# Two-layer decoder with cross-attention, ternary feed-forward blocks and a recurrence

A Trainium2 kernel in raw Bass, and a series of changes to it. Each change is traced through the code, then its result is given.

The kernel takes 32 tiles of 128 tokens through software pipelines, each a generator that `yield CUT` divides into stages. `run` emits slots, first unrolled, then in an `nc.Fori` loop, then as closing slots; slot m = 4r + j gives each stage the tile m - stage - delay, and the turns of a slot, each running its tile's next segment, are taken in the order of the yielded places. Each step increments a semaphore kept per engine and per `u`, each DMA one of its own by 16, and `Tile.wait` turns a mark and a distance `back` into a count; with an integer `r`, a wait whose target round lies outside 0 to 7 is dropped. In `cross_attention` a mate pipe, the cross pipe `pd` and, in layer 0, a quantising pipe run together. PSUM banks 0 to 2 hold scores, banks 4 to 6 the turned probabilities; `bank(3)` is shared by `pd` and the quantiser, `bank(7)` by `pd` and its mate.

## The inputs

The reference program's inputs, by name, type and shape:

~~~text
x: float32 [4, 1024, 256]
ctx_768: float32 [4, 77, 192]
L0_attn_w_attn: float32 [256, 768]
L0_attn_b_attn: float32 [768]
L0_attn_la_attn: float32 [256, 16]
L0_attn_lb_attn: float32 [16, 768]
L0_attn_w_proj: float32 [256, 256]
L0_attn_b_proj: float32 [256]
L0_attn_la_proj: float32 [256, 16]
L0_attn_lb_proj: float32 [16, 256]
L0_attn_kv_scale: float32 []
L0_attn_kv_zero_point: float32 []
L0_xattn_Wq: float32 [256, 256]
L0_xattn_bq: float32 [256]
L0_xattn_Wk: float32 [192, 256]
L0_xattn_bk: float32 [256]
L0_xattn_Wv: float32 [192, 256]
L0_xattn_bv: float32 [256]
L0_xattn_Wo: float32 [256, 256]
L0_xattn_bo: float32 [256]
L0_ffn_w1: float32 [1024, 256]
L0_ffn_conv_w: float32 [1024, 1, 3]
L0_ffn_conv_b: float32 [1024]
L0_ffn_w2: float32 [256, 1024]
L1_attn_A: float32 [64]
L1_attn_B_w: float32 [64, 256]
L1_attn_B_b: float32 [64]
L1_attn_C_w: float32 [256, 64]
L1_attn_C_b: float32 [256]
L1_attn_D_w: float32 [256, 256]
L1_attn_D_b: float32 [256]
L1_xattn_Wq: float32 [256, 1024]
L1_xattn_Wk: float32 [192, 1024]
L1_xattn_Wv: float32 [192, 1024]
L1_xattn_Wo: float32 [1024, 256]
L1_xattn_bo: float32 [256]
L1_ffn_ln1_g: float32 [256]
L1_ffn_ln1_b: float32 [256]
L1_ffn_w1: float32 [1024, 256]
L1_ffn_b1: float32 [1024]
L1_ffn_ln2_g: float32 [1024]
L1_ffn_ln2_b: float32 [1024]
L1_ffn_w2: float32 [256, 1024]
L1_ffn_b2: float32 [256]
~~~

## The kernel

This version passes the check below. Parts that the changes do not touch are left out, as marked.

~~~python
from contextlib import ExitStack
import numpy as np
import concourse.bass as bass
from concourse import mybir
from concourse.alu_op_type import AluOpType as ALU
F32 = mybir.dt.float32
BF16 = mybir.dt.bfloat16
ACT = mybir.ActivationFunctionType
AX = mybir.AxisListType
B, S, D = 4, 1024, 256
P = 128
NT = B * S // P
NC = S // P
KD = D // P
H0, DH0 = 16, 16
NCTX, DC = 77, 192
HID = 1024
KH = HID // P
STATE = 64
RANK = 16
LORA_SCALE = 2.0
SC = H0 * NCTX
VR, VN = 112, SC // 112
BANK = 512
MAGIC = 1.5 * 2.0 ** 23
EPS = 1e-5
NEG = -1e30
CROSS = 2
QUANT = 4
AT_TURN, AT_MATE, AT_X, AT_SCORES, AT_MATE_MM, AT_Q, AT_OUT, AT_QUANT, AT_PRODUCT = (
    0.02, 0.10, 0.16, 0.24, 0.32, 0.40, 0.56, 0.80, 0.90)
CUT = "cut"
OWN = None
class Tile:
    def __init__(self, pipe, r, u):
        self.pipe, self.r, self.u = pipe, r, u
        self.live, self.waited, self.count = False, {}, {}
        self.steps = pipe.phase(self)
    def advance(self):
        return next(self.steps, CUT)
    def enter(self, stage):
        for _ in range(stage):
            while self.advance() is not CUT:
                pass
        self.live = True
        return self
    def wait(self, eng, mark, back=0, pipe=None):
        p = pipe or self.pipe
        back = p.nbuf if back is OWN else back
        u = (self.u - back) % p.nbuf
        shift = (self.u - back) // p.nbuf
        if isinstance(self.r, int) and not 0 <= self.r + shift < NT // p.nbuf:
            return
        producer, k = p.marks[mark]
        if producer is None:
            eng.wait_ge(p.dma_sem(mark, u), (self.r + shift) * 16 + 16)
            return
        key = (eng.engine, producer, back, p.name)
        if self.waited.get(key, 0) >= k:
            return
        self.waited[key] = k
        eng.wait_ge(p.sem(producer, u), (self.r + shift) * p.per_tile[producer] + k)
    def waits(self, eng, waits):
        for w in waits:
            self.wait(eng, *(w if isinstance(w, tuple) else (w,)))
    def __call__(self, eng, waits, mark, emit, bare=False):
        self.count[eng.engine] = self.count.get(eng.engine, 0) + 1
        p = self.pipe
        if self.live:
            self.waits(eng, waits)
            if bare:
                eng.sem_inc(p.waits_done, 1)
            emit().then_inc(p.sem(eng.engine, self.u), 1)
        else:
            p.marks[mark] = (eng.engine, self.count[eng.engine])
    def dma(self, eng, waits, mark, out, in_):
        if self.live:
            self.waits(eng, waits)
            eng.dma_start(out(), in_()).then_inc(self.pipe.dma_sem(mark, self.u), 16)
        else:
            self.pipe.marks[mark] = (None, 0)
class Pipe:
# ... lines 83 to 101 left out
    def sem(self, producer, u):
        if (producer, u) not in self.sems:
            self.sems[producer, u] = self.nc.alloc_semaphore(f"{self.name}_{str(producer).split('.')[-1]}_{u}")
        return self.sems[producer, u]
    def dma_sem(self, mark, u):
        return self.sem("dma_" + mark, u)
def run(nc, n_tiles, pipes, first=2):
    nb = pipes[0][0].nbuf
    last = max(delay + len(p.places) for p, delay in pipes) - 1
    assert first * nb >= last
    def slot(r, j):
        turns = []
        for p, delay in pipes:
            assert p.nbuf == nb and len(p.places) <= nb
            for stage, places in enumerate(p.places):
                shift, u = divmod(j - stage - delay, nb)
                if isinstance(r, int) and not 0 <= (r + shift) * nb + u < n_tiles:
                    continue
                tile = Tile(p, r + shift, u).enter(stage)
                turns += [(at, -stage - delay, tile) for at in places]
        for *_, tile in sorted(turns, key=lambda x: x[:2]):
            tile.advance()
    n = n_tiles // nb
    for r in range(first):
        for j in range(nb):
            slot(r, j)
    with nc.Fori(first, n) as r:
        for j in range(nb):
            slot(r, j)
    for j in range(last):
        slot(n, j)
class Chain:
    def __init__(self, nc, ctx):
        self.nc, self.ctx, self.sems, self.count = nc, ctx, {}, {}
        self.last = []
    def sem(self, who):
        if who not in self.sems:
            self.sems[who] = self.ctx.enter_context(self.nc.semaphore("step_" + str(who).split(".")[-1]))
            self.count[who] = 0
        return self.sems[who]
    def wait(self, eng, after):
        for who, value in self.last if after is None else after:
            eng.wait_ge(self.sems[who], value)
    def step(self, eng, emit, after=None):
        self.wait(eng, after)
        emit().then_inc(self.sem(eng.engine), 1)
        self.count[eng.engine] += 1
        self.last = [(eng.engine, self.count[eng.engine])]
        return self.last
    def dma(self, eng, *pairs, after=None):
        self.wait(eng, after)
        for out, in_ in pairs:
            eng.dma_start(out, in_).then_inc(self.sem("loads"), 16)
            self.count["loads"] += 16
        self.last = [("loads", self.count["loads"])]
        return self.last
    def all(self):
        return list(self.count.items())
def decoder(nc, A, out):
    V, G, C, T, SP = nc.vector, nc.gpsimd, nc.scalar, nc.tensor, nc.sync
    top = ExitStack()
    with top:
        def sb(ctx, name, shape, dt=F32):
            return ctx.enter_context(nc.sbuf_tensor(name, shape, dt))
        def four(ctx, name, shape, dt=F32, n=4):
            return [sb(ctx, f"{name}{u}", shape, dt) for u in range(n)] * (4 // n)
        PS = top.enter_context(nc.psum_tensor("PS", [P, 8 * BANK], F32))
        def bank(i, n=1):
            return PS[:, i * BANK:(i + n) * BANK]
        X = sb(top, "X", [P, NT, D])
# ... lines 172 to 177 left out
        def token_row(t):
            return t.u * S + t.r * P
        def cut(at, size):
            return slice(at, at + size) if isinstance(at, int) else bass.ds(at, size)
        def tile_of_x(t):
            return X[:, cut(4 * t.r + t.u, 1), :].rearrange("p a d -> p (a d)")
        chain = Chain(nc, top)
        st, dma = chain.step, chain.dma
        def barrier():
            chain.wait(SP, chain.all())
            nc.all_engine_barrier()
            chain.last = []
        def row(name, lo=0, n=None):
            a = A[name]
            return (a if n is None else a[lo:lo + n]).partition_broadcast(P)
# ... lines 193 to 198 left out
        def norm_buffers(ctx, name):
            return [dict(six=sb(ctx, f"{name}_six{u}", [P, 2, 6]), mv=sb(ctx, f"{name}_mv{u}", [P, 2]),
                         ve=sb(ctx, f"{name}_ve{u}", [P, 1]), rstd=sb(ctx, f"{name}_rstd{u}", [P, 1]))
                    for u in range(4)]
        def norm(t, nb, tag, waits, src, dst, war=(), at=None):
            w = src.shape[-1]
            for h in range(-(-w // BANK)):
                n = min(BANK, w)
                yield at and at[0]
                t(V, waits if h == 0 else [], f"{tag}_stats",
                  lambda: V.bn_stats(nb["six"][:, h, :], src[:, h * n:(h + 1) * n]))
            k = -(-w // BANK)
            yield
            t(V, [f"{tag}_stats"], f"{tag}_aggr",
              lambda: V.bn_aggr(nb["mv"][:, :], nb["six"][:, 0:k, :].rearrange("p a b -> p (a b)")), bare=True)
            yield
            t(V, [f"{tag}_aggr"], f"{tag}_ve",
              lambda: V.tensor_scalar(nb["ve"][:, :], nb["mv"][:, 1:2], EPS, None, ALU.add))
            yield
            t(G, [f"{tag}_ve"], f"{tag}_rstd",
              lambda: G.tensor_tensor(nb["rstd"][:, :], nb["ve"][:, :], neghalf[:, :], ALU.pow))
            yield at and at[1]
            t(V, [f"{tag}_rstd", *war], tag,
              lambda: V.tensor_scalar(dst, src, nb["mv"][:, 0:1], nb["rstd"][:, :], ALU.subtract, ALU.mult))
        def transposes(src, dst, n):
            idm = identb if src.dtype == BF16 else ident
            for i in range(n):
                last = T.transpose(dst[:, i * P:(i + 1) * P], src[:, i * P:(i + 1) * P], idm[:, :])
            return last
        W = S + 2
# ... lines 229 to 236 left out
        Q = q_region[:, :].rearrange("p (t d) -> p t d", d=D)
        O = Q
        qkv = ExitStack()
        K = sb(qkv, "K", [P, NT, D], BF16)
# ... lines 241 to 276 left out
        def pair_view(store, t):
            b, c = t.u, t.r
            v = store[:, :, :].rearrange("p (b h) (c d) -> p b h c d", b=B, d=32)
            return v[:, b:b + 1, :, cut(c, 1), :].rearrange("p b h c d -> p (b h) (c d)")
        def a_tile(t):
# ... lines 282 to 290 left out
            def products():
                for c, m in ((0, BANK), (BANK, D)):
                    for k in range(KD):
                        last = T.matmul(acc[:, c:c + m], xT[u][:, k * P:(k + 1) * P], wqkv[:, k, c:c + m],
                                        start=k == 0, stop=k == KD - 1)
                return last
# ... lines 297 to 323 left out
            yield
        def finish(pipe, *stores):
            for mark in stores:
                for u in range(pipe.nbuf):
                    SP.wait_ge(pipe.dma_sem(mark, u), 16 * (NT // pipe.nbuf))
            nc.all_engine_barrier()
            nc.clear_and_free_semaphores(list(pipe.sems.values()))
            nc.all_engine_barrier()
# ... lines 332 to 341 left out
        QE = four(ph, "QE", [P, NC, 2, 64], BF16, n=2)
        KE = four(ph, "KE", [P, NC, 2, 64], BF16, n=2)
        KT = four(ph, "KT", [P, S], BF16)
        QT1 = four(ph, "QT1", [P, S], BF16, n=2)
        QT2 = four(ph, "QT2", [P, S], BF16, n=2)
        MX = four(ph, "MX", [P, 2, 12], n=2)
        nm, n1 = four(ph, "nm", [P, NC, 2], n=2), four(ph, "n1", [P, NC, 2], n=2)
        PT = [sb(ph, f"PT{i}", [P, BANK]) for i in range(4)]
        OT = four(ph, "OT", [P, S], n=2)
# ... lines 351 to 367 left out
        BY_QUERY = [[(3, 0, 4, 3)], [(4, 0, 4, 4)], [(5, 0, 4, 5)], [(6, 0, 4, 6)], [(7, 0, 4, 7)], [(7, 4, 4, 11)],
                    [(0, 0, 1, 0), (6, 4, 3, 10)], [(1, 0, 2, 1), (5, 4, 2, 9)], [(2, 0, 3, 2), (4, 4, 1, 8)]]
        BY_KEY = [[(0, 4, 4)], [(0, 0, 4)], [(1, 4, 4)], [(2, 4, 4)], [(3, 4, 4)], [(4, 4, 4)],
                  [(1, 1, 3), (7, 7, 1)], [(2, 2, 2), (6, 6, 2)], [(3, 3, 1), (5, 5, 3)]]
        NB = len(BY_KEY)
        def flat(x):
            return x.rearrange("p c h d -> p (c h d)")
        def b_tile(t):
# ... lines 376 to 494 left out
            t(V, ["b_out"], "b_off",
              lambda: V.tensor_scalar(ost[u][:, :, :], ost[u][:, :, :], kvs[:, 3:4], None, ALU.add))
            t.dma(SP, ["b_off"], "b_ost", lambda: O[:, cut(idx, 1), :].rearrange("p a d -> p (a d)"),
                  lambda: ost[u][:, :, :].rearrange("p c d -> p (c d)"))
            yield
        pb = Pipe(nc, top, "attn", b_tile)
        run(nc, NT, [(pb, 0)])
        finish(pb, "b_ost")
        ph.close()
        qkv.close()
        def projection(ph):
            xs, oc, oT = four(ph, "c_xs", [P, D], n=2), four(ph, "oc", [P, D], n=2), four(ph, "oT", [P, D], n=2)
            y = xn = xs
            nb = norm_buffers(ph, "nC")
            def c_tile(t):
                u = t.u
                t.dma(SP, [("c_tr", 2)], "c_o", lambda: oc[u][:, :].rearrange("p (h d) -> p h d", d=32), lambda: pair_view(O, t))
                t.dma(SP, [("c_st", 2)], "c_x", lambda: xs[u][:, :], lambda: x_rows[cut(token_row(t), P), :])
                yield 0.5
                t(G, ["c_x"], "c_xb", lambda: G.tensor_tensor(xs[u][:, :], xs[u][:, :], bp[:, :], ALU.add))
                yield CUT
                yield AT_MATE
                if t.live:
                    t.wait(T, "d_y", CROSS + 3, t.pipe.mate)
                t(T, ["c_o", ("mate_y", 1)], "c_tr", lambda: transposes(oc[u], bank(7), KD))
                t(C, ["c_tr", ("c_mm", 2)], "c_oT", lambda: C.copy(oT[u][:, :], bank(7)[:, 0:D]))
                def products():
                    for k in range(KD):
                        last = T.matmul(bank(7)[:, 0:D], oT[u][:, k * P:(k + 1) * P], wp[:, k, :],
                                        start=k == 0, stop=k == KD - 1)
                    return last
                yield AT_MATE_MM
                t(T, ["c_oT"], "c_mm", products)
                t(V, ["c_mm", "c_xb"], "mate_y", lambda: V.tensor_add(y[u][:, :], bank(7)[:, 0:D], xs[u][:, :]))
                yield from norm(t, nb[u], "c_xn", ["mate_y"], y[u][:, :], xn[u][:, :], at=(0.5, 0.7))
                t.dma(SP, ["c_xn"], "c_st", lambda: tile_of_x(t), lambda: xn[u][:, :])
                yield 1.0
            return Pipe(nc, top, "proj", c_tile), "c_st"
        def cross_attention(layer, mate, after=None):
            L = f"L{layer}_xattn_"
            narrow = layer == 0
            dh = 16 if narrow else 64
            nblk, hb = H0 * dh // P, P // dh
            wdt = hb * NCTX
            inner = H0 * dh
            meets = [(i, j) for i in range(VN) for j in range(nblk) if j * wdt < (i + 1) * VR and (j + 1) * wdt > i * VR]
            ph = ExitStack()
            bo = sb(ph, L + "bo", [P, D])
            hm = sb(ph, L + "hm", [P, hb])
            bcol = sb(ph, L + "bcol", [P, 3, nblk])
            if narrow:
                KX = sb(ph, L + "KX", [P, nblk, B, wdt])
                VB = sb(ph, L + "VB", [VR, len(meets), B, P])
                wq = sb(ph, L + "wq", [P, KD, inner])
                wo = sb(ph, L + "wo", [P, nblk, D])
            else:
                M = sb(ph, L + "M", [P, KD, B, SC])
                VW = sb(ph, L + "VW", [VR, VN, B, D])
            pre = ExitStack()
            if not narrow:
                wo = take(nblk, D)
            ctxT = sb(pre, L + "ctxT", [P, 2, B * NCTX])
# ... lines 557 to 561 left out
            if not narrow:
                wq = sb(pre_k, L + "wq", [P, KD, inner])
                wqT = sb(pre_k, L + "wqT", [P, KD, inner])
                KX = sb(pre_k, L + "KX", [P, nblk, wdt])
            def rows_of(name):
                return [A[L + name][k * P:k * P + n, :] for k, n in cw]
            dma(SP, (ctx_s[:, :, :], A["ctx_768"].rearrange("b k c -> k b c")),
                *((wk[0:n, k, :], src) for (k, n), src in zip(cw, rows_of("Wk"))),
                (wq[:, :, :], A[L + "Wq"].rearrange("(k p) n -> p k n", p=P)),
                (wo[:, :, :], A[L + "Wo"].rearrange("(k p) n -> p k n", p=P)), (bo[:, :], row(L + "bo")))
            if narrow:
                with nc.allow_non_contiguous_dma("three bias vectors"):
                    loads = dma(SP, *((bcol[:, i, :], A[L + n].rearrange("(k p) -> p k", p=P))
# ... lines 575 to 584 left out
            def turn_ctx():
                for k, n in cw:
                    for b in range(B):
                        last = T.transpose(bank(k)[0:n, b * NCTX:(b + 1) * NCTX], ctx_s[:, b, k * P:k * P + n],
                                           ident[0:NCTX, 0:NCTX])
                return last
# ... lines 591 to 596 left out
                    def products():
                        for k, n in cw:
                            last = T.matmul(bank(j)[:, 0:B * NCTX], w_[0:n, k, j * P:(j + 1) * P], ctxT[0:n, k, :],
                                            start=k == 0, stop=k == 1)
                        return last
# ... lines 602 to 605 left out
            def expand(dst, b, after, j0=0, j1=nblk):
                n = j1 - j0
                return st(V, lambda: V.tensor_mul(
                    dst.rearrange("p j (h k) -> p j h k", h=hb),
                    kT[:, j0:j1, b * NCTX:(b + 1) * NCTX].unsqueeze(2).broadcast_to([P, n, hb, NCTX]),
                    hm[:, :].unsqueeze(1).unsqueeze(3).broadcast_to([P, n, hb, NCTX])), after=after)
# ... lines 612 to 617 left out
                def turn_w(k):
                    for j in range(nblk):
                        last = T.transpose(bank(2 * k, 2)[:, j * P:(j + 1) * P], wq[:, k, j * P:(j + 1) * P], ident[:, :])
                    return last
# ... lines 622 to 638 left out
                        def spread():
                            copy = V.tensor_copy if eng is V else C.copy
                            copy(M[:, k, b, 0:6 * wdt].rearrange("p (a n) -> p a n", a=2),
                                 bank(4 * k, 2).rearrange("p (a n) -> p a n", a=2)[:, :, 0:3 * wdt])
                            return copy(M[:, k, b, 6 * wdt:], bank(4 * k + 2)[:, 0:2 * wdt])
# ... lines 644 to 660 left out
            for b in range(B):
                for h, eng in ((0, V), (1, C)):
# ... lines 663 to 672 left out
                    def v_products():
# ... lines 674 to 680 left out
                        return last
                    used[h] = st(T, turn_v if narrow else v_products, after=expanded + free[h])
                    copy = V.tensor_copy if eng is V else C.copy
                    first, n, w_ = (mine[0][0], len(mine), P) if narrow else (6 * h, min(6, VN - 6 * h), D)
                    dst = VB if narrow else VW
                    src = PS[0:VR, 4 * h * BANK:4 * h * BANK + n * w_].rearrange("p (a b) -> p a b", b=w_)
                    free[h] = st(eng, lambda: copy(dst[:, first:first + n, b, :], src), after=used[h])
            barrier()
            pre.close()
            xs, xT = four(ph, L + "xs", [P, D], n=2), four(ph, L + "xT", [P, D], n=2)
            xb = four(ph, L + "xb", [P, D])
            s = four(ph, L + "s", [P, SC])
            mx, den = four(ph, L + "mx", [P, H0]), four(ph, L + "den", [P, H0])
            pT = four(ph, L + "pT", [VR, VN * P], n=2)
            y = xn = xb
            nb = norm_buffers(ph, L + "n")
            if narrow:
                qT, oT = four(ph, L + "qT", [P, D], n=2), four(ph, L + "oT", [P, D], n=2)
            mate_pipe, mate_store = mate(ph)
            def by_head(a):
                return a.rearrange("p (h k) -> p h k", h=H0)
            def over_keys(a):
                return a[:, :].unsqueeze(2).broadcast_to([P, H0, NCTX])
            def d_tile(t):
                u = t.u
                if t.live:
                    t.wait(SP, mate_store, 0, mate_pipe)
                t.dma(SP, [("d_tr", 2), ("d_xb", 2)], "d_x", lambda: xs[u][:, :], lambda: tile_of_x(t))
                yield AT_X
                if t.live and after:
                    t.wait(T, "e_rsb", QUANT + 2, pa)
                t(T, ["d_x", ("d_qT" if narrow else "d_xT", 1)], "d_tr", lambda: transposes(xs[u], bank(3), KD))
                t(C, ["d_tr", ("d_q" if narrow else "d_sc", 2)], "d_xT", lambda: C.copy(xT[u][:, :], bank(3)[:, 0:D]))
                if narrow:
                    def q_products():
                        for j in range(nblk):
                            for k in range(KD):
                                last = T.matmul(bank(3)[:, j * P:(j + 1) * P], wq[:, k, j * P:(j + 1) * P],
                                                xT[u][:, k * P:(k + 1) * P], start=k == 0, stop=k == KD - 1)
                        return last
                    yield AT_Q
                    t(T, ["d_xT"], "d_q", q_products)
                    def with_bias():
                        for j in range(nblk):
                            last = C.activation(qT[u][:, j * P:(j + 1) * P], bank(3)[:, j * P:(j + 1) * P], ACT.Identity,
                                                bias=bcol[:, 0, j:j + 1], scale=1.0)
                        return last
                    t(C, ["d_q", ("d_sc", 2)], "d_qT", with_bias)
                yield 0.7
                t(G, ["d_x", ("d_st", OWN)], "d_xb", lambda: G.tensor_tensor(xb[u][:, :], xs[u][:, :], bo[:, :], ALU.add))
                yield CUT
                ps = PS[:, 0:SC]
                def products():
                    for c in range(0, SC, BANK):
                        end = min(c + BANK, SC)
                        if narrow:
                            for j in range(nblk):
                                a, z = max(c, j * wdt), min(end, (j + 1) * wdt)
                                if a < z:
                                    last = T.matmul(ps[:, a:z], qT[u][:, j * P:(j + 1) * P],
                                                    KX[:, j, u, a - j * wdt:z - j * wdt], start=True, stop=True)
                        else:
                            for k in range(KD):
                                last = T.matmul(ps[:, c:end], xT[u][:, k * P:(k + 1) * P], M[:, k, u, c:end],
                                                start=k == 0, stop=k == KD - 1)
                    return last
                yield AT_SCORES
                if narrow:
                    t(T, ["d_qT", ("d_clip", 1)], "d_sc", products)
                    t(V, ["d_sc", ("d_ptr", OWN)], "d_clip",
                      lambda: V.tensor_scalar(s[u][:, :], ps, 1e4, -1e4, ALU.min, ALU.max))
                else:
                    t(T, ["d_xT", ("d_sub", 1)], "d_sc", products)
                yield AT_MATE_MM + 0.02
                src = s[u][:, :] if narrow else ps
                t(V, ["d_clip" if narrow else "d_sc", ("d_sub", OWN)], "d_mx",
                  lambda: V.tensor_reduce(mx[u][:, :], by_head(src), AX.X, ALU.max))
                yield AT_MATE_MM + 0.04
                t(V, ["d_mx", ("d_ptr", OWN)], "d_sub",
                  lambda: V.tensor_sub(by_head(s[u][:, :]), by_head(src), over_keys(mx[u])))
                yield AT_OUT + 0.02
                t(C, ["d_sub"], "d_exp", lambda: C.activation(s[u][:, :], s[u][:, :], ACT.Exp))
                yield CUT
                yield 0.05
                t(V, ["d_exp", ("d_p", OWN)], "d_den",
                  lambda: V.tensor_reduce(den[u][:, :], by_head(s[u][:, :]), AX.X, ALU.add))
                t(V, ["d_den"], "d_rden", lambda: V.reciprocal(den[u][:, :], den[u][:, :]))
                t(G, ["d_rden"], "d_p",
                  lambda: G.tensor_tensor(by_head(s[u][:, :]), by_head(s[u][:, :]), over_keys(den[u]), ALU.mult))
                yield CUT
                def turn():
                    for i in range(VN):
                        last = T.transpose(PS[0:VR, 4 * BANK + i * P:4 * BANK + (i + 1) * P],
                                           s[u][:, i * VR:(i + 1) * VR], ident[:, :])
                    return last
                yield AT_TURN
                t(T, ["d_p", ("d_pT", 1)], "d_ptr", turn)
                t(C, ["d_ptr", ("d_mm" if not narrow else "d_o", 2)], "d_pT",
                  lambda: C.copy(pT[u][:, :], PS[0:VR, 4 * BANK:4 * BANK + VN * P]))
                if narrow:
                    def o_products():
                        for j in range(nblk):
                            of_j = [(n, i) for n, (i, jj) in enumerate(meets) if jj == j]
                            for n, i in of_j:
                                last = T.matmul(bank(7)[:, j * P:(j + 1) * P], VB[:, n, u, :],
                                                pT[u][:, i * P:(i + 1) * P], start=n == of_j[0][0], stop=n == of_j[-1][0])
                        return last
                    yield AT_OUT
                    if t.live:
                        t.wait(T, "mate_y", -(CROSS + 2), mate_pipe)
                    t(T, ["d_pT", ("d_y", 1)], "d_o", o_products)
                    yield AT_OUT + 0.04
                    t(C, ["d_o", ("d_mm", 2)], "d_oT", lambda: C.copy(oT[u][:, :], bank(7)[:, 0:D]))
                def products():
                    if narrow:
                        for j in range(nblk):
                            last = T.matmul(bank(7)[:, 0:D], oT[u][:, j * P:(j + 1) * P], wo[:, j, :],
                                            start=j == 0, stop=j == nblk - 1)
                    else:
                        for i in range(VN):
                            last = T.matmul(bank(7)[:, 0:D], pT[u][:, i * P:(i + 1) * P], VW[:, i, u, :],
                                            start=i == 0, stop=i == VN - 1)
                    return last
                yield AT_PRODUCT if narrow else AT_OUT
                if not narrow and t.live:
                    t.wait(T, "mate_y", -(CROSS + 2), mate_pipe)
                t(T, ["d_oT" if narrow else "d_pT", ("d_y", 1)], "d_mm", products)
                yield AT_PRODUCT + 0.02
                t(V, ["d_mm", "d_xb"], "d_y",
                  lambda: V.tensor_add(y[u][:, :], bank(7)[:, 0:D], xb[u][:, :]))
                yield from norm(t, nb[u], "d_xn", ["d_y"], y[u][:, :], xn[u][:, :], at=(0.94, 0.98))
                t.dma(SP, ["d_xn"], "d_st", lambda: tile_of_x(t), lambda: xn[u][:, :])
                yield 1.0
            pd = Pipe(nc, top, f"cross{layer}", d_tile)
            mate_pipe.mate = pd
            pipes = [(mate_pipe, 0), (pd, CROSS)]
            if after:
                pa, a_stores = after(ph, pd)
                pipes.append((pa, CROSS + QUANT))
            run(nc, NT, pipes)
            finish(mate_pipe, mate_store)
            finish(pd, "d_st")
            if after:
                finish(pa, *a_stores)
            ph.close()
        def ternary(ctx, name, dram, rows, cols, scale):
            kr, kc = rows // P, cols // P
            wT = sb(ctx, name, [P, kc, rows], BF16)
            pre = ExitStack()
            w = sb(pre, name + "_w", [P, kr, cols])
            wb = sb(pre, name + "_wb", [P, kr, cols], BF16)
            part, inv = sb(pre, name + "_part", [P, 1]), sb(pre, name + "_inv", [P, 1])
            dma(SP, (w[:, :, :], dram.rearrange("(k p) n -> p k n", p=P)))
            st(V, lambda: V.tensor_reduce(part[:, :], w[:, :, :], AX.XY, ALU.add, apply_absolute_value=True))
            st(T, lambda: T.matmul(bank(0)[:, 0:1], ones[:, :], part[:, :], start=True, stop=True))
            st(V, lambda: V.tensor_scalar(scale, bank(0)[:, 0:1], 1.0 / (rows * cols), 1e-5, ALU.mult, ALU.max))
            st(V, lambda: V.reciprocal(inv[:, :], scale))
            st(V, lambda: V.tensor_scalar(w[:, :, :], w[:, :, :], inv[:, :], 1.0, ALU.mult, ALU.min))
            st(V, lambda: V.tensor_scalar(w[:, :, :], w[:, :, :], -1.0, MAGIC, ALU.max, ALU.add))
            st(V, lambda: V.tensor_scalar(wb[:, :, :], w[:, :, :], MAGIC, None, ALU.subtract))
            for c in range(kc):
                tb = bank(c % 8).bitcast(BF16)
                def turn():
                    for r in range(kr):
                        last = T.transpose(tb[:, r * P:(r + 1) * P], wb[:, r, c * P:(c + 1) * P], identb[:, :])
                    return last
# ... lines 847 to 851 left out
        def quantise(t, tag, waits, src, amax, qs, tmp, dst, least=1e-5, war=(), war_t=(), war_s=()):
# ... lines 853 to 862 left out
            t(V, [f"{tag}_qs", *war_t], f"{tag}_sc",
              lambda: V.tensor_scalar(tmp, src, qs, MAGIC, ALU.mult, ALU.add))
            yield
            t(V, [f"{tag}_sc", *war], tag, lambda: V.tensor_scalar(dst, tmp, MAGIC, None, ALU.subtract))
        XQ = v_region[:, B * W:].bitcast(BF16).rearrange("p (k b w) -> p k b w", k=KD, b=B)
        RS = v_region[:, 0:B * W].rearrange("p (b w) -> p b w", b=B)
        def quantisation(ph, pd):
            st(V, lambda: V.memset(XQ[:, :, :, 0:W:W - 1], 0.0))
            st(V, lambda: V.memset(RS[:, :, 0:W:W - 1], 0.0))
            barrier()
            xs = four(ph, "e_xs", [P, D], n=2)
            amax, qs = four(ph, "e_amax", [P, 1]), four(ph, "e_qs", [P, 1])
            dsc = four(ph, "e_dsc", [P, P], n=2)
            xq = four(ph, "e_xq", [P, D], BF16, n=2)
            xqT, rsb = four(ph, "e_xqT", [P, KD, P], BF16, n=2), four(ph, "e_rsb", [P, P], n=2)
            def e_tile(t):
                u = t.u
                if t.live:
                    t.wait(SP, "d_st", 0, pd)
                t.dma(SP, [("e_xq", 2)], "e_x", lambda: xs[u][:, :], lambda: tile_of_x(t))
                yield 0.42
                yield from quantise(t, "e_xq", ["e_x"], xs[u][:, :], amax[u][:, :], qs[u][:, :], xs[u][:, :], xq[u][:, :],
                                    war=[("e_tr", 2)], war_s=[("e_ds", OWN)])
                t(V, ["e_xq_clip", ("e_bc", 2)], "e_ds",
                  lambda: V.tensor_copy(dsc[u][:, :], amax[u][:, :].broadcast_to([P, P])))
                yield CUT
                tb = bank(3)[:, D:2 * D].bitcast(BF16)
                yield AT_QUANT
                if t.live:
                    t.wait(T, "d_qT", -QUANT - 1, pd)
                t(T, ["e_xq", ("e_rsb", 1)], "e_tr", lambda: transposes(xq[u], tb, KD))
                t(T, ["e_ds"], "e_bc",
                  lambda: T.matmul(bank(3)[:, 0:P], dsc[u][:, :], ident[:, :], start=True, stop=True))
                t(C, ["e_tr", "e_bc", ("e_st", 2)], "e_xqT",
                  lambda: C.copy(xqT[u][:, :, :].rearrange("p k n -> p (k n)"), tb[:, 0:D]))
                t(C, ["e_bc", ("e_rst", 2)], "e_rsb", lambda: C.copy(rsb[u][:, :], bank(3)[:, 0:P]))
                b, c = u, t.r
                t.dma(SP, ["e_xqT"], "e_st",
                      lambda: XQ[:, :, b, cut(c * P + 1, P)], lambda: xqT[u][:, :, :])
                t.dma(SP, ["e_rsb"], "e_rst",
                      lambda: RS[:, b, cut(c * P + 1, P)], lambda: rsb[u][:, :])
                yield 1.0
            return Pipe(nc, top, "quant0", e_tile), ("e_st", "e_rst")
        cross_attention(0, projection, quantisation)
        mid.close()
        WIN = S // NT
        taken = [0]
        def take(*shape):
            n = int(np.prod(shape))
            at, taken[0] = taken[0], taken[0] + n
            v = q_region[:, at:at + n]
            return v if len(shape) == 1 else v.rearrange("p (a b) -> p a b", a=shape[0])
        ST, BU = take(2, S), take(2, S)
# ... lines 916 to 941 left out
        def ffn0_recurrence():
# ... lines 943 to 955 left out
            HW = P + 2
# ... lines 957 to 977 left out
                def products():
                    for j in range(KH):
                        for k in range(KD):
                            at = (j // 3) * BANK + (j % 3) * HW
                            last = T.matmul(PS[:, at:at + HW], w1T[:, k, j * P:(j + 1) * P], xh[u][:, k, :],
                                            start=k == 0, stop=k == KD - 1)
                    return last
# ... lines 985 to 994 left out
                def centre():
                    for j in range(KH):
                        last = C.activation(c0[u][:, j, :], h[u][:, j, 1:P + 1], ACT.Identity,
                                            bias=cb[:, j:j + 1], scale=cw[:, j, 1:2])
                    return last
                yield CUT
                t(C, ["f_h", ("f_silu", 2)], "f_cC", centre)
                def tap(k, src, dst):
                    for j in range(KH):
                        last = V.scalar_tensor_tensor(dst[u][:, j, :], h[u][:, j, k:k + P], cw[:, j, k:k + 1],
                                                      src[u][:, j, :], ALU.mult, ALU.add)
                    return last
# ... lines 1007 to 1033 left out
                def products():
                    for k in range(KH):
                        last = T.matmul(bank(7)[:, 0:D], hqT[u][:, k * P:(k + 1) * P], w2T[:, k, :],
                                        start=k == 0, stop=k == KH - 1)
                    return last
# ... lines 1039 to 1051 left out
                def products():
                    for k in range(KD):
                        last = T.matmul(bank(3)[rows, D:D + P], BwT[:, k, :], xT[u][:, k * P:(k + 1) * P],
                                        start=k == 0, stop=k == KD - 1)
                    return last
# ... lines 1057 to 1067 left out
            step = nc.alloc_semaphore("rec_step")
            def h_tile(t):
                u = t.u
                if t.live:
                    t.wait(SP, "h_end", OWN)
                    for back in range(4):
                        t.wait(SP, "f_bst", u - back, pf)
                t.dma(SP, [], "h_bu", lambda: bw_[u][:, :, :],
                      lambda: BU[:, :, cut((4 * t.r + u) * WIN, WIN)])
# ... lines 1077 to 1083 left out
                for i in range(WIN):
                    if i:
                        yield
                    if t.live:
                        for g in range(2):
                            src = sw[(u - 1) % 4][:, g, WIN - 1:WIN] if i == 0 else sw[u][:, g, i - 1:i]
# ... lines 1090 to 1093 left out
                yield
                if t.live:
                    C.wait_ge(step, 2 * WIN)
                t(C, [], "h_end", lambda: C.nop())
                t.dma(SP, ["h_end"], "h_sst", lambda: ST[:, :, cut((4 * t.r + u) * WIN, WIN)],
                      lambda: sw[u][:, :, :])
                yield
            phh = Pipe(nc, top, "rec", h_tile)
            run(nc, NT, [(pf, 0), (phh, 7)], first=4)
            finish(pf, "f_st", "f_bst")
            finish(phh, "h_sst")
            ph.close()
        def recurrence_output(ph):
            xs, xT, ss = four(ph, "i_xs", [P, D], n=2), four(ph, "i_xT", [P, D], n=2), four(ph, "i_ss", [P, P])
            xb = four(ph, "i_xb", [P, D])
            y = xn = xb
            nb = norm_buffers(ph, "i_n")
            def i_tile(t):
                u = t.u
                rows = slice(64 * (u % 2), 64 * (u % 2) + 64)
                t.dma(SP, [("i_tr", 2), ("i_xb", 2)], "i_x", lambda: xs[u][:, :], lambda: tile_of_x(t))
                t.dma(SP, [("i_mm", OWN)], "i_s", lambda: ss[u][rows, :],
                      lambda: ST[rows, u // 2, cut(t.r * P, P)])
                yield 0.5
                t(G, ["i_x", ("i_st", OWN)], "i_xb", lambda: G.tensor_tensor(xb[u][:, :], xs[u][:, :], cd[:, :], ALU.add))
                yield CUT
                yield AT_MATE
                if t.live:
                    t.wait(T, "d_y", CROSS + 3, t.pipe.mate)
                t(T, ["i_x", ("mate_y", 1)], "i_tr", lambda: transposes(xs[u], bank(7), KD))
                t(C, ["i_tr", ("i_mm", 2)], "i_xT", lambda: C.copy(xT[u][:, :], bank(7)[:, 0:D]))
                def products():
                    acc = bank(7)[:, 0:D]
                    for k in range(KD):
                        T.matmul(acc, xT[u][:, k * P:(k + 1) * P], DwT[:, k, :], start=k == 0, stop=False)
                    return T.matmul(acc, ss[u][rows, :], CwT[rows, :], start=False, stop=True)
                yield AT_MATE_MM
                t(T, ["i_xT", "i_s"], "i_mm", products)
                t(V, ["i_mm", "i_xb"], "mate_y", lambda: V.tensor_add(y[u][:, :], bank(7)[:, 0:D], xb[u][:, :]))
                yield from norm(t, nb[u], "i_xn", ["mate_y"], y[u][:, :], xn[u][:, :], at=(0.5, 0.7))
                t.dma(SP, ["i_xn"], "i_st", lambda: tile_of_x(t), lambda: xn[u][:, :])
                yield 1.0
            return Pipe(nc, top, "rec_out", i_tile), "i_st"
        def ffn1():
            ph = ExitStack()
            sc1, sc2 = sb(ph, "j_sc1", [P, 1]), sb(ph, "j_sc2", [P, 1])
            w1T = ternary(ph, "j_w1T", A["L1_ffn_w1"], HID, D, sc1[:, :])
            w2T = ternary(ph, "j_w2T", A["L1_ffn_w2"], D, HID, sc2[:, :])
            for s_ in (sc1, sc2):
                st(V, lambda: V.tensor_scalar(s_[:, :], s_[:, :], 1.0 / 127.0, None, ALU.mult))
            g1_, b1_ = sb(ph, "j_g1", [P, D]), sb(ph, "j_b1", [P, D])
            g2_, b2_ = sb(ph, "j_g2", [P, HID]), sb(ph, "j_b2", [P, HID])
            bh, bo = sb(ph, "j_bh", [P, HID]), sb(ph, "j_bo", [P, D])
            dma(SP, *((d[:, :], row("L1_ffn_" + n)) for d, n in
                      ((g1_, "ln1_g"), (b1_, "ln1_b"), (g2_, "ln2_g"), (b2_, "ln2_b"), (bh, "b1"), (bo, "b2"))))
            barrier()
            xs, xb, l1 = four(ph, "j_xs", [P, D]), four(ph, "j_xb", [P, D]), four(ph, "j_l1", [P, D])
            amax, qs, ds = four(ph, "j_amax", [P, 1]), four(ph, "j_qs", [P, 1]), four(ph, "j_ds", [P, 1])
            amax2, qs2, ds2 = four(ph, "j_amax2", [P, 1]), four(ph, "j_qs2", [P, 1]), four(ph, "j_ds2", [P, 1])
            tmp, xq, xqT = four(ph, "j_tmp", [P, D]), four(ph, "j_xq", [P, D], BF16), four(ph, "j_xqT", [P, D], BF16)
            h = four(ph, "j_h", [P, HID])
            tmp2, hq, hqT = four(ph, "j_tmp2", [P, HID], n=2), four(ph, "j_hq", [P, HID], BF16, n=2), four(ph, "j_hqT", [P, HID], BF16, n=2)
            y, xn = four(ph, "j_y", [P, D]), four(ph, "j_xn", [P, D])
            nb1, nb2, nb3 = (norm_buffers(ph, f"j_n{i}") for i in range(3))
            def j_tile(t):
                u = t.u
                yield
                t.dma(SP, [("j_ln", OWN), ("j_xb", OWN)], "j_x", lambda: xs[u][:, :], lambda: tile_of_x(t))
                yield
                t(G, ["j_x", ("j_y", OWN)], "j_xb", lambda: G.tensor_tensor(xb[u][:, :], xs[u][:, :], bo[:, :], ALU.add))
                yield from norm(t, nb1[u], "j_ln", ["j_x", ("j_xq_sc", OWN)], xs[u][:, :], l1[u][:, :])
                yield
                t(V, ["j_ln"], "j_lg", lambda: V.tensor_mul(l1[u][:, :], l1[u][:, :], g1_[:, :]))
                yield
                t(V, ["j_lg"], "j_lb", lambda: V.tensor_add(l1[u][:, :], l1[u][:, :], b1_[:, :]))
                yield from quantise(t, "j_xq", ["j_lb"], l1[u][:, :], amax[u][:, :], qs[u][:, :], tmp[u][:, :], xq[u][:, :],
                         war=[("j_tr", OWN)], war_s=[("j_ds", OWN)])
                yield
                t(V, ["j_xq_clip", ("j_h", OWN)], "j_ds",
                  lambda: V.tensor_scalar(ds[u][:, :], amax[u][:, :], sc1[:, :], None, ALU.mult))
                yield CUT
                tb = bank(0).bitcast(BF16)
                yield
# ... lines 1177 to 1179 left out
                def products():
                    for c in range(2):
                        for k in range(KD):
                            last = T.matmul(bank(1 + 2 * (u % 2) + c), xqT[u][:, k * P:(k + 1) * P],
                                            w1T[:, k, c * BANK:(c + 1) * BANK], start=k == 0, stop=k == KD - 1)
                    return last
# ... lines 1186 to 1209 left out
                def products():
                    for k in range(KH):
                        last = T.matmul(bank(7)[:, 0:D], hqT[u][:, k * P:(k + 1) * P], w2T[:, k, :],
                                        start=k == 0, stop=k == KH - 1)
                    return last
# ... lines 1215 to 1231 left out
INPUTS = ["x", "ctx_768", "L0_attn_w_attn", "L0_attn_b_attn", "L0_attn_la_attn", "L0_attn_lb_attn", "L0_attn_w_proj",
# ... lines 1233 to 1238 left out
def kernel(**inputs):
# ... lines 1240 to 1243 left out
    for name in INPUTS:
# ... lines 1245 to 1247 left out
        aps[name] = nc.dram_tensor(f"in_{name}", a.shape, F32, kind="ExternalInput").ap()
    out = nc.dram_tensor("out_0", (B, S, D), F32, kind="ExternalOutput").ap()
# ... lines 1250 to 1254 left out
~~~

## The check

Each version is built for the chip and then run in the instruction-level simulator with its race detector on. The run must end, and the outputs must be finite and agree with the reference within bounds. A version can fail by a data race (a PSUM bank conflict among them), a semaphore race, a deadlock, NaN or inf, wrong values, a read of memory that it has not written, or a refusal by the build. The simulator fills memory that was never written with NaN and refuses most reads of bytes that still belong to an earlier tile.

## Change 1, to the kernel above

~~~diff
--- before.py
+++ after.py
@@ -25,10 +25,10 @@
 MAGIC = 1.5 * 2.0 ** 23
 EPS = 1e-5
 NEG = -1e30
-CROSS = 2
-QUANT = 4
-AT_TURN, AT_MATE, AT_X, AT_SCORES, AT_MATE_MM, AT_Q, AT_OUT, AT_QUANT, AT_PRODUCT = (
-    0.02, 0.10, 0.16, 0.24, 0.32, 0.40, 0.56, 0.80, 0.90)
+CROSS = 3
+QUANT = 5
+AT_QUANT, AT_MATE, AT_SCORES, AT_MATE_MM, AT_X, AT_OUT, AT_Q, AT_PRODUCT, AT_TURN = (
+    0.02, 0.06, 0.10, 0.20, 0.30, 0.40, 0.60, 0.70, 0.85)
 CUT = "cut"
 OWN = None
 class Tile:
@@ -526,7 +526,7 @@
                 yield AT_MATE_MM
                 t(T, ["c_oT"], "c_mm", products)
                 t(V, ["c_mm", "c_xb"], "mate_y", lambda: V.tensor_add(y[u][:, :], bank(7)[:, 0:D], xs[u][:, :]))
-                yield from norm(t, nb[u], "c_xn", ["mate_y"], y[u][:, :], xn[u][:, :], at=(0.5, 0.7))
+                yield from norm(t, nb[u], "c_xn", ["mate_y"], y[u][:, :], xn[u][:, :], at=(0.5, 0.65))
                 t.dma(SP, ["c_xn"], "c_st", lambda: tile_of_x(t), lambda: xn[u][:, :])
                 yield 1.0
             return Pipe(nc, top, "proj", c_tile), "c_st"
@@ -708,7 +708,7 @@
                 t.dma(SP, [("d_tr", 2), ("d_xb", 2)], "d_x", lambda: xs[u][:, :], lambda: tile_of_x(t))
                 yield AT_X
                 if t.live and after:
-                    t.wait(T, "e_rsb", QUANT + 2, pa)
+                    t.wait(T, "e_rsb", QUANT + 1, pa)
                 t(T, ["d_x", ("d_qT" if narrow else "d_xT", 1)], "d_tr", lambda: transposes(xs[u], bank(3), KD))
                 t(C, ["d_tr", ("d_q" if narrow else "d_sc", 2)], "d_xT", lambda: C.copy(xT[u][:, :], bank(3)[:, 0:D]))
                 if narrow:
@@ -758,16 +758,15 @@
                 yield AT_MATE_MM + 0.04
                 t(V, ["d_mx", ("d_ptr", OWN)], "d_sub",
                   lambda: V.tensor_sub(by_head(s[u][:, :]), by_head(src), over_keys(mx[u])))
-                yield AT_OUT + 0.02
+                yield AT_Q + 0.02
                 t(C, ["d_sub"], "d_exp", lambda: C.activation(s[u][:, :], s[u][:, :], ACT.Exp))
                 yield CUT
-                yield 0.05
+                yield 0.30
                 t(V, ["d_exp", ("d_p", OWN)], "d_den",
                   lambda: V.tensor_reduce(den[u][:, :], by_head(s[u][:, :]), AX.X, ALU.add))
                 t(V, ["d_den"], "d_rden", lambda: V.reciprocal(den[u][:, :], den[u][:, :]))
                 t(G, ["d_rden"], "d_p",
                   lambda: G.tensor_tensor(by_head(s[u][:, :]), by_head(s[u][:, :]), over_keys(den[u]), ALU.mult))
-                yield CUT
                 def turn():
                     for i in range(VN):
                         last = T.transpose(PS[0:VR, 4 * BANK + i * P:4 * BANK + (i + 1) * P],
@@ -777,6 +776,7 @@
                 t(T, ["d_p", ("d_pT", 1)], "d_ptr", turn)
                 t(C, ["d_ptr", ("d_mm" if not narrow else "d_o", 2)], "d_pT",
                   lambda: C.copy(pT[u][:, :], PS[0:VR, 4 * BANK:4 * BANK + VN * P]))
+                yield CUT
                 if narrow:
                     def o_products():
                         for j in range(nblk):
@@ -808,7 +808,7 @@
                 yield AT_PRODUCT + 0.02
                 t(V, ["d_mm", "d_xb"], "d_y",
                   lambda: V.tensor_add(y[u][:, :], bank(7)[:, 0:D], xb[u][:, :]))
-                yield from norm(t, nb[u], "d_xn", ["d_y"], y[u][:, :], xn[u][:, :], at=(0.94, 0.98))
+                yield from norm(t, nb[u], "d_xn", ["d_y"], y[u][:, :], xn[u][:, :], at=(0.75, 0.85))
                 t.dma(SP, ["d_xn"], "d_st", lambda: tile_of_x(t), lambda: xn[u][:, :])
                 yield 1.0
             pd = Pipe(nc, top, f"cross{layer}", d_tile)
@@ -817,7 +817,7 @@
             if after:
                 pa, a_stores = after(ph, pd)
                 pipes.append((pa, CROSS + QUANT))
-            run(nc, NT, pipes)
+            run(nc, NT, pipes, first=3)
             finish(mate_pipe, mate_store)
             finish(pd, "d_st")
             if after:
@@ -889,7 +889,7 @@
                 tb = bank(3)[:, D:2 * D].bitcast(BF16)
                 yield AT_QUANT
                 if t.live:
-                    t.wait(T, "d_qT", -QUANT - 1, pd)
+                    t.wait(T, "d_qT", -QUANT, pd)
                 t(T, ["e_xq", ("e_rsb", 1)], "e_tr", lambda: transposes(xq[u], tb, KD))
                 t(T, ["e_ds"], "e_bc",
                   lambda: T.matmul(bank(3)[:, 0:P], dsc[u][:, :], ident[:, :], start=True, stop=True))
@@ -1130,7 +1130,7 @@
                 yield AT_MATE_MM
                 t(T, ["i_xT", "i_s"], "i_mm", products)
                 t(V, ["i_mm", "i_xb"], "mate_y", lambda: V.tensor_add(y[u][:, :], bank(7)[:, 0:D], xb[u][:, :]))
-                yield from norm(t, nb[u], "i_xn", ["mate_y"], y[u][:, :], xn[u][:, :], at=(0.5, 0.7))
+                yield from norm(t, nb[u], "i_xn", ["mate_y"], y[u][:, :], xn[u][:, :], at=(0.5, 0.65))
                 t.dma(SP, ["i_xn"], "i_st", lambda: tile_of_x(t), lambda: xn[u][:, :])
                 yield 1.0
             return Pipe(nc, top, "rec_out", i_tile), "i_st"
~~~

The change raises `CROSS` and `QUANT` by one, reorders the `AT_` places, moves `d_ptr` and `d_pT` one stage earlier, shifts the `e_rsb` and `d_qT` waits, and peels three rounds in `run`. Two things are to be checked: whether `e_tr`, `e_bc` and `d_tr` take turns on `bank(3)` under the new waits, and whether the mate tile and `d_o` take turns on `bank(7)` without a cycle.

With `CROSS = 3` and `QUANT = 5`, slot m holds stage 0 of cross tile m-3 and stage 1 of quantiser tile m-9. On the tensor queue `e_tr` and `e_bc` come at 0.02, `d_tr` at 0.30, `d_q` at 0.60. `e_tr` waits for `d_qT` of tile (m-9)+5 = m-4, the last `bank(3)` reader of slot m-1. `d_tr` waits for `e_rsb` of tile (m-3)-6 = m-9, whose count includes `e_xqT`; `d_q` waits for `d_xT`. Each write to `bank(3)` follows the read before it.

On `bank(7)`, `c_tr` at 0.06 waits for `d_y` of tile (m-1)-6 = m-7, emitted in slot m-1, and `c_mm` waits for `c_oT`. `d_o` lies behind three `CUT`s, so it is stage 3, tile m-6, place 0.40. It waits for `mate_y` of tile (m-6)+5 = m-1, emitted at 0.20, and for `d_y` one back; `d_mm` waits for `d_oT`.

`d_pT` at 0.85 waits for `d_o` of tile m-7, from slot m-1. All these waits name work emitted earlier, so no circle closes, and 12 peeled slots cover `last` = 9.

Verdict: it passes the check.

Result: the version passed the check.

## Change 2, on top of change 1

~~~diff
--- before.py
+++ after.py
@@ -708,7 +708,7 @@
                 t.dma(SP, [("d_tr", 2), ("d_xb", 2)], "d_x", lambda: xs[u][:, :], lambda: tile_of_x(t))
                 yield AT_X
                 if t.live and after:
-                    t.wait(T, "e_rsb", QUANT + 1, pa)
+                    t.wait(T, "e_rsb", QUANT + 2, pa)
                 t(T, ["d_x", ("d_qT" if narrow else "d_xT", 1)], "d_tr", lambda: transposes(xs[u], bank(3), KD))
                 t(C, ["d_tr", ("d_q" if narrow else "d_sc", 2)], "d_xT", lambda: C.copy(xT[u][:, :], bank(3)[:, 0:D]))
                 if narrow:
~~~

The change makes `d_tr` wait for the `e_rsb` copy `QUANT + 2` tiles back in place of `QUANT + 1`. Two things are to be checked: whether in steady slots `d_tr` writes `bank(3)` only after `e_rsb` emitted earlier in that slot has read it, and whether the same order holds in the closing slots, once no mate tile is left.

In the version it starts from, `CROSS` is 3 and `QUANT` is 5: slot m holds stage 0 of cross tile m-3 and stage 1 of quantiser tile m-9. `e_rsb` reads `bank(3)[:, 0:P]` at 0.02 and `d_tr` writes columns 0 to 255 at 0.30. `QUANT + 2` back from m-3 is tile m-10, the copy of slot m-1. In steady slots a detour remains: `c_oT` stands behind `e_rsb` on the scalar queue, strict FIFO by the Trainium skill's page "PSUM — Partial Sum Buffer", and `c_mm` at 0.20 waits for `c_oT` ahead of `d_tr`.

In slot 33 the mate tile would be 32, so neither `c_oT` nor `c_mm` is emitted. `d_tr` of tile 30 waits for its load, for `e_rsb` of tile 23 and for `d_qT` of tile 29. `d_sc` ahead of it waits for that `d_qT` and for `d_clip` of tile 28, both from slot 32.

None of these follows `e_rsb` of tile 24. The tensor engine may write `bank(3)` while the scalar engine reads the same columns.

Verdict: it fails with a data race.

Result: the version failed with a data race.

~~~text
PsumBankConflict: PSUM bank conflict (core 0): PE WRITE(PS) and the earlier Activation READ(PS) both use PSUM bank 3, partitions 0-31, and nothing orders them: the earlier instruction is Activation instruction #938 and engine PE is only synchronized with Activation instructions through #934. Two engines may not access one 2048-byte PSUM bank within the same 32-partition quadrant at the same time, reads included and whether or not their bytes overlap (here partitions 0-127 on Activation and 0-127 on PE): the bank is one single-ported RAM per partition and the hardware does not arbitrate. On trn2 the NEFF runs to completion and NRT reports TRAINIUM_NC_ERROR_TYPE_PSUM_COLLISION (NRT_EXEC_COMPLETED_WITH_ERR, code 1004), a colliding read can return corrupted data and a colliding Activation or DVE write is mostly dropped; measured for every pairing of a PE write, an Activation read or write and a DVE read or write in one block, clean across quadrants and across banks. Order the two with a semaphore wait, or put them on different banks. (neuron-cc's scheduler fences such pairs, in a pass concourse does not run; Tile serializes the accesses to each PSUM bank.)
[cut]
~~~

## Change 3, on top of change 1

~~~diff
--- before.py
+++ after.py
@@ -701,15 +701,21 @@
                 return a.rearrange("p (h k) -> p h k", h=H0)
             def over_keys(a):
                 return a[:, :].unsqueeze(2).broadcast_to([P, H0, NCTX])
+            def l_tile(t):
+                yield 0.88
+                if t.live:
+                    t.wait(SP, mate_store, 0, mate_pipe)
+                    t.wait(SP, "d_tr", 2, pd)
+                    t.wait(SP, "d_xb", 2, pd)
+                t.dma(SP, [], "l_x", lambda: xs[t.u][:, :], lambda: tile_of_x(t))
             def d_tile(t):
                 u = t.u
+                yield AT_X
                 if t.live:
-                    t.wait(SP, mate_store, 0, mate_pipe)
-                t.dma(SP, [("d_tr", 2), ("d_xb", 2)], "d_x", lambda: xs[u][:, :], lambda: tile_of_x(t))
-                yield AT_X
+                    t.wait(T, "l_x", 0, pl)
                 if t.live and after:
                     t.wait(T, "e_rsb", QUANT + 1, pa)
-                t(T, ["d_x", ("d_qT" if narrow else "d_xT", 1)], "d_tr", lambda: transposes(xs[u], bank(3), KD))
+                t(T, [("d_qT" if narrow else "d_xT", 1)], "d_tr", lambda: transposes(xs[u], bank(3), KD))
                 t(C, ["d_tr", ("d_q" if narrow else "d_sc", 2)], "d_xT", lambda: C.copy(xT[u][:, :], bank(3)[:, 0:D]))
                 if narrow:
                     def q_products():
@@ -727,7 +733,9 @@
                         return last
                     t(C, ["d_q", ("d_sc", 2)], "d_qT", with_bias)
                 yield 0.7
-                t(G, ["d_x", ("d_st", OWN)], "d_xb", lambda: G.tensor_tensor(xb[u][:, :], xs[u][:, :], bo[:, :], ALU.add))
+                if t.live:
+                    t.wait(G, "l_x", 0, pl)
+                t(G, [("d_st", OWN)], "d_xb", lambda: G.tensor_tensor(xb[u][:, :], xs[u][:, :], bo[:, :], ALU.add))
                 yield CUT
                 ps = PS[:, 0:SC]
                 def products():
@@ -813,12 +821,14 @@
                 yield 1.0
             pd = Pipe(nc, top, f"cross{layer}", d_tile)
             mate_pipe.mate = pd
-            pipes = [(mate_pipe, 0), (pd, CROSS)]
+            pl = Pipe(nc, top, f"fetch{layer}", l_tile)
+            pipes = [(mate_pipe, 0), (pl, CROSS - 1), (pd, CROSS)]
             if after:
                 pa, a_stores = after(ph, pd)
                 pipes.append((pa, CROSS + QUANT))
             run(nc, NT, pipes, first=3)
             finish(mate_pipe, mate_store)
+            finish(pl)
             finish(pd, "d_st")
             if after:
                 finish(pa, *a_stores)
~~~

The change moves the load of `xs` out of `d_tile` into a new pipe of `l_tile`, placed one slot earlier, and makes `d_tr` and `d_xb` wait on `l_x`. Two things are to be checked: whether `l_x` overwrites `xs` only after `d_tr` and `d_xb` from two tiles back have read it, and whether each `l_x` reads its rows of `X` only after `mate_store` has landed.

`xs` has two buffers, so tiles i and i-2 share one. The new pipe has delay `CROSS - 1` = 2, so slot m loads tile m-2 at 0.88. Before that, SP waits in `pd` for `d_tr` and `d_xb` two back: tile m-4, emitted in slot m-1 at 0.30 and 0.7. Those two are the readers of `xs` in `d_tile`. The readers of tile m-2 come in slot m+1, and both wait for `l_x` with back 0, a count of 16r+16, the whole DMA. Each read thus lies between its own load and the next load into that buffer.

`t.wait(SP, mate_store, 0, mate_pipe)` asks for the store of tile m-2. Mate stage 1 of that tile ran in slot m-1, its store behind the norm's step at 0.65, and the count is again 16r+16, so the rows of `X` have landed.

The three SP waits and the two on `l_x` all name work of an earlier slot, which closes no circle. `finish(pl)` clears its semaphores behind an all-engine barrier, after every `l_x` wait.

Verdict: it passes the check.

Result: the version passed the check.

## Change 4, to the kernel above

~~~diff
--- before.py
+++ after.py
@@ -808,7 +808,7 @@
                 yield AT_PRODUCT + 0.02
                 t(V, ["d_mm", "d_xb"], "d_y",
                   lambda: V.tensor_add(y[u][:, :], bank(7)[:, 0:D], xb[u][:, :]))
-                yield from norm(t, nb[u], "d_xn", ["d_y"], y[u][:, :], xn[u][:, :], at=(0.94, 0.98))
+                yield from norm(t, nb[u], "d_xn", ["d_y"], y[u][:, :], xn[u][:, :], at=(0.75, 0.85))
                 t.dma(SP, ["d_xn"], "d_st", lambda: tile_of_x(t), lambda: xn[u][:, :])
                 yield 1.0
             pd = Pipe(nc, top, f"cross{layer}", d_tile)
~~~

The change sets the places of the `d_xn` norm to 0.75 and 0.85 while `d_mm` and `d_y` keep 0.90 and 0.92. Two things are to be checked: whether the sorted places in `run` still emit every producer so that no engine queue waits on work behind it, and whether `d_o`, `d_oT`, `d_mm` and `d_y` keep their turns on `bank(7)`.

Each turn in `run` does only `tile.advance()`, which runs the generator's next segment. Yielding 0.75 and 0.85 after 0.90 therefore cannot reorder one tile's work. The turns at 0.02, 0.56 and 0.60 come first; the next runs `d_mm`, then `d_y`, then the norm and `d_st`. `d_mm` waits for `d_oT` from 0.60, `d_y` for `d_mm` and for a `d_xb` of slot m-3, and each norm step for the step before it. `d_st` of tile m-5 is still emitted in slot m; `e_x` of that tile and `d_xb` of tile m-1, which wait for it, come in slot m+1. Every producer stands ahead of its waiter.

On `bank(7)`, `c_tr` at 0.10 waits for `d_y` of tile (m-1)-5 = m-6, from slot m-1; `c_mm` at 0.32 waits for `c_oT`. `d_o` at 0.56 waits for `mate_y` of tile (m-5)+4 = m-1, emitted at 0.32, and for `d_y` one back. `d_mm` waits for `d_oT`, and `d_y` for `d_mm`. The mate uses the bank no more after `mate_y`, so `d_mm` meets nothing.

Verdict: it passes the check.

Result: the version passed the check.

## Change 5, on top of change 1

~~~diff
--- before.py
+++ after.py
@@ -758,10 +758,10 @@
                 yield AT_MATE_MM + 0.04
                 t(V, ["d_mx", ("d_ptr", OWN)], "d_sub",
                   lambda: V.tensor_sub(by_head(s[u][:, :]), by_head(src), over_keys(mx[u])))
-                yield AT_Q + 0.02
+                yield AT_OUT + 0.02
                 t(C, ["d_sub"], "d_exp", lambda: C.activation(s[u][:, :], s[u][:, :], ACT.Exp))
                 yield CUT
-                yield 0.30
+                yield 0.05
                 t(V, ["d_exp", ("d_p", OWN)], "d_den",
                   lambda: V.tensor_reduce(den[u][:, :], by_head(s[u][:, :]), AX.X, ALU.add))
                 t(V, ["d_den"], "d_rden", lambda: V.reciprocal(den[u][:, :], den[u][:, :]))
~~~

The change emits `d_exp` at `AT_OUT + 0.02` in place of `AT_Q + 0.02`, and `d_den` with its followers at 0.05 in place of 0.30. Two things are to be checked: whether `d_exp` and `d_oT` stand in the scalar queue in an order that closes no cycle, and whether `d_den` and `d_p` touch `s` only after the `d_exp` of the same tile.

In slot m the scalar queue takes `d_xT` at 0.30, `d_exp` of tile m-4 at 0.42, `d_oT` of tile m-6 at 0.44 and `d_qT` at 0.60. `d_exp` waits for `d_sub`, emitted at 0.24; behind that stand `d_mx`, `d_clip` and `d_sc` at 0.10, which waits for `d_qT` of slot m-1 and the previous `d_clip`. `d_oT` waits for `d_o` at 0.40, which waits for `d_pT` of slot m-1, `mate_y` at 0.20 and `d_y` of tile m-7. Nothing that frees `d_exp` waits for that `d_oT`, so the new neighbours close no cycle.

`d_den` at 0.05 works on tile m-5, whose `d_exp` was emitted in slot m-1. `d_exp` is the third of five scalar steps in layer 0, so the wait is for 5r+3 on that `u`; in layer 1, second of three, it is 3r+2. `d_rden` waits for `d_den`, `d_p` for `d_rden`, `d_ptr` at 0.85 for `d_p`.

`s` has four buffers: `d_clip` and `d_sub` of slot m use that of tile m-4, freed by `("d_ptr", OWN)` on tile m-8. `d_den` and `d_p` meet only finished exponentials.

Verdict: it passes the check.

Result: the version passed the check.

## Change 6, on top of change 3

~~~diff
--- before.py
+++ after.py
@@ -526,7 +526,7 @@
                 yield AT_MATE_MM
                 t(T, ["c_oT"], "c_mm", products)
                 t(V, ["c_mm", "c_xb"], "mate_y", lambda: V.tensor_add(y[u][:, :], bank(7)[:, 0:D], xs[u][:, :]))
-                yield from norm(t, nb[u], "c_xn", ["mate_y"], y[u][:, :], xn[u][:, :], at=(0.5, 0.65))
+                yield from norm(t, nb[u], "c_xn", ["mate_y"], y[u][:, :], xn[u][:, :], at=(0.5, 0.7))
                 t.dma(SP, ["c_xn"], "c_st", lambda: tile_of_x(t), lambda: xn[u][:, :])
                 yield 1.0
             return Pipe(nc, top, "proj", c_tile), "c_st"
~~~

The change moves the last step of the `c_xn` norm, and the `c_st` store after it, from place 0.65 to 0.7. Two things are to be checked: whether the `c_st` that each `l_x` waits for stands ahead of that wait in the SP queue, and whether the vector and GpSimd queues, with `d_y` and `d_xb` near the same place, stay free of a cycle.

In slot m, `c_st` of mate tile m-1 is issued on SP behind its wait for `c_xn`, now at 0.7. `l_x` at 0.88 of the same slot loads tile m-2 and waits for the `c_st` of tile m-2, emitted in slot m-1. The store of tile m-1 is awaited in slot m+1, by `l_x` and by `c_x` of tile m+1 with its `("c_st", 2)`. Both stand behind the store in the SP queue.

At 0.7 three turns tie, and `-stage - delay` sorts them: `d_mm` with -6, `d_xb` with -3, then `c_xn` with -1. `d_y` follows at 0.72. `c_xn` waits for `c_xn_rstd`, emitted by an earlier turn of its own generator. `d_xb` of tile m-3 waits for `l_x` of tile m-3 and, through `OWN`, for `d_st` of tile m-7, both emitted in slot m-1.

`d_y` of tile m-6 waits for `d_mm`, just emitted, and for a `d_xb` of slot m-3. `d_mm` waits for `d_oT` at 0.44 and an older `d_y`. Every target lies earlier in emission, so neither the vector nor the GpSimd queue closes a cycle.

Verdict: it passes the check.

Result: the version passed the check.

## Change 7, to the kernel above

~~~diff
--- before.py
+++ after.py
@@ -788,7 +788,7 @@
                     yield AT_OUT
                     if t.live:
                         t.wait(T, "mate_y", -(CROSS + 2), mate_pipe)
-                    t(T, ["d_pT", ("d_y", 1)], "d_o", o_products)
+                    t(T, ["d_pT"], "d_o", o_products)
                     yield AT_OUT + 0.04
                     t(C, ["d_o", ("d_mm", 2)], "d_oT", lambda: C.copy(oT[u][:, :], bank(7)[:, 0:D]))
                 def products():
~~~

The change removes from `d_o` the wait for the `d_y` of the tile before. Two things are to be checked: whether in steady slots the remaining `d_pT` and `mate_y` waits keep `d_o` from writing `bank(7)` before the previous `d_y` has read it, and whether that order also holds in the closing slots, where `Tile.wait` returns early for `mate_y` tiles out of range.

Slot m holds stage 1 of mate tile m-1 and stage 3 of cross tile m-5. `d_o` writes `bank(7)` at 0.56; `d_y` of tile m-6 reads it from slot m-1, place 0.92. In steady slots `c_tr` at 0.10 waits on the tensor queue for `d_y` `CROSS + 3` = 5 back from m-1, tile m-6, ahead of `d_o`. The order holds there.

From slot 33 no mate tile is left: `c_tr` is absent and the `mate_y` wait, asking for round 8, returns. In slot 33 `d_tr` of tile 31 still waits for its load, which SP issued after its wait for `d_xn` of tile 27, itself behind that tile's `d_y`; the Trainium skill's page "DMA: Bandwidth & Descriptors" puts such waits before dispatch.

In slot 34 stage 0 is empty too. `d_o` of tile 29 waits for `d_pT`, hence `d_ptr`, hence `d_p` of tile 29 and `d_pT` of tile 28; `d_sc` ahead of it waits for `d_qT` of tile 31 and `d_clip` of tile 30. None follows `d_y` of tile 28, so the tensor engine may write `bank(7)` during that read.

Verdict: it fails with a data race.

Result: the version failed with a data race.

~~~text
PsumBankConflict: PSUM bank conflict (core 0): PE WRITE(PS) and the earlier DVE READ(PS) both use PSUM bank 7, partitions 0-31, and nothing orders them: the earlier instruction is DVE instruction #2242 and engine PE is only synchronized with DVE instructions through #2234. Two engines may not access one 2048-byte PSUM bank within the same 32-partition quadrant at the same time, reads included and whether or not their bytes overlap (here partitions 0-127 on DVE and 0-127 on PE): the bank is one single-ported RAM per partition and the hardware does not arbitrate. On trn2 the NEFF runs to completion and NRT reports TRAINIUM_NC_ERROR_TYPE_PSUM_COLLISION (NRT_EXEC_COMPLETED_WITH_ERR, code 1004), a colliding read can return corrupted data and a colliding Activation or DVE write is mostly dropped; measured for every pairing of a PE write, an Activation read or write and a DVE read or write in one block, clean across quadrants and across banks. Order the two with a semaphore wait, or put them on different banks. (neuron-cc's scheduler fences such pairs, in a pass concourse does not run; Tile serializes the accesses to each PSUM bank.)
[cut]
~~~

## Change 8, on top of change 1

~~~diff
--- before.py
+++ after.py
@@ -808,7 +808,7 @@
                 yield AT_PRODUCT + 0.02
                 t(V, ["d_mm", "d_xb"], "d_y",
                   lambda: V.tensor_add(y[u][:, :], bank(7)[:, 0:D], xb[u][:, :]))
-                yield from norm(t, nb[u], "d_xn", ["d_y"], y[u][:, :], xn[u][:, :], at=(0.75, 0.85))
+                yield from norm(t, nb[u], "d_xn", ["d_y"], y[u][:, :], xn[u][:, :], at=(0.94, 0.98))
                 t.dma(SP, ["d_xn"], "d_st", lambda: tile_of_x(t), lambda: xn[u][:, :])
                 yield 1.0
             pd = Pipe(nc, top, f"cross{layer}", d_tile)
~~~

The change emits the `d_xn` norm at 0.94 and 0.98 in place of 0.75 and 0.85, so `d_st` is issued later in its slot. Two things are to be checked: whether the `d_st` that `e_x` and `d_xb` wait for is always issued ahead of the work it holds up, and whether the norm's vector and GpSimd steps close no cycle with the next slot's work.

In the version it starts from, slot m holds stage 3 of cross tile m-6, stage 0 of cross tile m-3 and stage 0 of quantiser tile m-8. `d_st` of tile m-6 now follows the norm step at 0.98. `e_x` of tile m-8 waits for `d_st` of tile m-8, emitted in slot m-2. `d_xb` at 0.7 waits through `OWN` for `d_st` of tile m-7, emitted in slot m-1. Tile 31 stores in slot 37 and is fetched by `e_x` in slot 39, so the closing slots keep the order.

`d_mm` at 0.70 and `d_y` at 0.72 still precede 0.94. `d_xn_stats` waits for `d_y`, and aggregate, `d_xn_ve`, `d_xn_rstd` on GpSimd and `d_xn` each wait for the step before; `war` is empty here. These targets are all emitted earlier in the same slot.

In slot m+1 the vector queue reaches `d_clip`, and GpSimd reaches `d_p`, behind the norm. They can be held up by it, yet no norm step waits for them. `c_tr` waits for `d_y` and not for `d_xn`, so `bank(7)` is handed on from 0.72 and no cycle closes.

Verdict: it passes the check.

Result: the version passed the check.
